# One-hot plane construction split between VectorE and ScalarE, with the row mask built in three parts

A Trainium2 kernel in raw Bass, reviewed for correctness before it was run.

## The reference

~~~python
import numpy as np
import jax
import jax.numpy as jnp
def _softmax(x, axis=-1):
    return jax.nn.softmax(x, axis=axis)
def _gelu(x):
    return jax.nn.gelu(x, approximate=True)
def _silu(x):
    return jax.nn.silu(x)
def _sigmoid(x):
    return jax.nn.sigmoid(x)
def _layernorm(x, axis=-1, eps=1e-05):
    m = jnp.mean(x, axis=axis, keepdims=True)
    v = jnp.var(x, axis=axis, keepdims=True)
    return (x - m) / jnp.sqrt(v + eps)
def _scatter_add(tgt, idx, src, axis=0):
    return tgt.at[idx].add(src)
def _segment_sum(src, seg, n):
    return jax.ops.segment_sum(src, seg, n)
kernel_name = 'mk_dlrm_tower_d1_rec_r8_2d8ee4'
def setup_inputs(seed: int=0):
    np.random.seed(seed)
    _w = jnp.asarray
    def _rec_inputs():
        import jax
        import jax.numpy as jnp
        _tk = jax.random.key(seed)
        dense_ctx = jax.random.normal(jax.random.fold_in(_tk, 190), (2048, 16), jnp.float32)
        ids = jnp.stack([jax.random.randint(jax.random.fold_in(_tk, 200 + f), (2048,), 0, v, jnp.int32) for f, v in enumerate([12500, 1250, 1250, 125000, 1000, 1250, 12500, 1000, 12500, 125000, 1000, 12500, 1250, 1000, 125000, 1000])], axis=1)
        tbl_0 = 0.05 * jax.random.normal(jax.random.fold_in(_tk, 500 + 0), (12500, 16), jnp.float32)
        tbl_1 = 0.05 * jax.random.normal(jax.random.fold_in(_tk, 500 + 1), (1250, 16), jnp.float32)
        tbl_2 = 0.05 * jax.random.normal(jax.random.fold_in(_tk, 500 + 2), (1250, 16), jnp.float32)
        tbl_3 = 0.05 * jax.random.normal(jax.random.fold_in(_tk, 500 + 3), (125000, 16), jnp.float32)
        tbl_4 = 0.05 * jax.random.normal(jax.random.fold_in(_tk, 500 + 4), (1000, 16), jnp.float32)
        tbl_5 = 0.05 * jax.random.normal(jax.random.fold_in(_tk, 500 + 5), (1250, 16), jnp.float32)
        tbl_6 = 0.05 * jax.random.normal(jax.random.fold_in(_tk, 500 + 6), (12500, 16), jnp.float32)
        tbl_7 = 0.05 * jax.random.normal(jax.random.fold_in(_tk, 500 + 7), (1000, 16), jnp.float32)
        tbl_8 = 0.05 * jax.random.normal(jax.random.fold_in(_tk, 500 + 8), (12500, 16), jnp.float32)
        tbl_9 = 0.05 * jax.random.normal(jax.random.fold_in(_tk, 500 + 9), (125000, 16), jnp.float32)
        tbl_10 = 0.05 * jax.random.normal(jax.random.fold_in(_tk, 500 + 10), (1000, 16), jnp.float32)
        tbl_11 = 0.05 * jax.random.normal(jax.random.fold_in(_tk, 500 + 11), (12500, 16), jnp.float32)
        tbl_12 = 0.05 * jax.random.normal(jax.random.fold_in(_tk, 500 + 12), (1250, 16), jnp.float32)
        tbl_13 = 0.05 * jax.random.normal(jax.random.fold_in(_tk, 500 + 13), (1000, 16), jnp.float32)
        tbl_14 = 0.05 * jax.random.normal(jax.random.fold_in(_tk, 500 + 14), (125000, 16), jnp.float32)
        tbl_15 = 0.05 * jax.random.normal(jax.random.fold_in(_tk, 500 + 15), (1000, 16), jnp.float32)
        _rk = jax.random.fold_in(_tk, 7)
        r_x0 = -0.000233584 + 0.999828 * jax.random.normal(jax.random.fold_in(_rk, 101), (2048, 39, 16), jnp.float32)
        W_top1 = 0.0606339 * jax.random.normal(jax.random.fold_in(_tk, 801), (272, 512), jnp.float32)
        W_top2 = 0.0441942 * jax.random.normal(jax.random.fold_in(_tk, 802), (512, 256), jnp.float32)
        W_top3 = 0.0625 * jax.random.normal(jax.random.fold_in(_tk, 803), (256, 1), jnp.float32)
        b_top1 = jnp.zeros((512,), jnp.float32)
        b_top2 = jnp.zeros((256,), jnp.float32)
        return (dense_ctx, ids, tbl_0, tbl_1, tbl_2, tbl_3, tbl_4, tbl_5, tbl_6, tbl_7, tbl_8, tbl_9, tbl_10, tbl_11, tbl_12, tbl_13, tbl_14, tbl_15, r_x0, W_top1, b_top1, W_top2, b_top2, W_top3)
    dense_ctx, ids, tbl_0, tbl_1, tbl_2, tbl_3, tbl_4, tbl_5, tbl_6, tbl_7, tbl_8, tbl_9, tbl_10, tbl_11, tbl_12, tbl_13, tbl_14, tbl_15, r_x0, W_top1, b_top1, W_top2, b_top2, W_top3 = _rec_inputs()
    def _L0_rec_setup():
        import jax, jax.numpy as jnp
        import numpy as np
        B, S, F, D, K = (1024, 16, 39, 16, 16)
        key = jax.random.key(seed)
        k1, k2, k3, k4, k5 = jax.random.split(key, 5)
        xl = jax.random.normal(k1, (B, S, D), dtype=jnp.float32)
        x0 = jax.random.normal(k2, (B, F, D), dtype=jnp.float32)
        w = jnp.broadcast_to(jnp.eye(D, dtype=jnp.float32), (K, D, D)) + 0.02 * jax.random.normal(k3, (K, D, D), dtype=jnp.float32)
        alpha = jnp.ones((S * F, K), dtype=jnp.float32) + 0.02 * jax.random.normal(k4, (S * F, K), dtype=jnp.float32)
        hv = jnp.ones((K, D, 1), dtype=jnp.float32) + 0.02 * jax.random.normal(k5, (K, D, 1), dtype=jnp.float32)
        return {'xl': xl, 'x0': x0, 'w': w, 'alpha': alpha, 'hv': hv}
    _L0_rec_all = _L0_rec_setup()
    _L0_rec_in = {k: v for k, v in _L0_rec_all.items() if k in ('w', 'alpha', 'hv')}
    del _L0_rec_all
    return {'dense_ctx': dense_ctx, 'ids': ids, 'tbl_0': tbl_0, 'tbl_1': tbl_1, 'tbl_2': tbl_2, 'tbl_3': tbl_3, 'tbl_4': tbl_4, 'tbl_5': tbl_5, 'tbl_6': tbl_6, 'tbl_7': tbl_7, 'tbl_8': tbl_8, 'tbl_9': tbl_9, 'tbl_10': tbl_10, 'tbl_11': tbl_11, 'tbl_12': tbl_12, 'tbl_13': tbl_13, 'tbl_14': tbl_14, 'tbl_15': tbl_15, 'r_x0': r_x0, 'W_top1': W_top1, 'b_top1': b_top1, 'W_top2': W_top2, 'b_top2': b_top2, 'W_top3': W_top3, 'L0_rec_w': _L0_rec_in['w'], 'L0_rec_alpha': _L0_rec_in['alpha'], 'L0_rec_hv': _L0_rec_in['hv']}
def reference(dense_ctx, ids, tbl_0, tbl_1, tbl_2, tbl_3, tbl_4, tbl_5, tbl_6, tbl_7, tbl_8, tbl_9, tbl_10, tbl_11, tbl_12, tbl_13, tbl_14, tbl_15, r_x0, W_top1, b_top1, W_top2, b_top2, W_top3, L0_rec_w, L0_rec_alpha, L0_rec_hv):
    import jax
    import jax.numpy as jnp
    def _L0_rec_ref(xl, x0, w, alpha, hv):
        import jax, jax.numpy as jnp
        import numpy as np
        B, S, F, D, K = (1024, 16, 39, 16, 16)
        b, s, d = xl.shape
        f = x0.shape[1]
        A = jnp.repeat(x0, s, axis=1)
        Bm = jnp.repeat(xl, f, axis=2).reshape(b, s * f, d)
        out = jnp.einsum('bnh,bnd,nk,khd,kd->bkh', A, Bm, alpha, w, hv[..., 0])
        return out
    e = jnp.stack([tbl_0[ids[:, 0]], tbl_1[ids[:, 1]], tbl_2[ids[:, 2]], tbl_3[ids[:, 3]], tbl_4[ids[:, 4]], tbl_5[ids[:, 5]], tbl_6[ids[:, 6]], tbl_7[ids[:, 7]], tbl_8[ids[:, 8]], tbl_9[ids[:, 9]], tbl_10[ids[:, 10]], tbl_11[ids[:, 11]], tbl_12[ids[:, 12]], tbl_13[ids[:, 13]], tbl_14[ids[:, 14]], tbl_15[ids[:, 15]]], axis=1)
    z = _L0_rec_ref(e, r_x0, L0_rec_w, L0_rec_alpha, L0_rec_hv)
    z = z.reshape(z.shape[0], -1)
    h = jnp.concatenate([z, dense_ctx], axis=1)
    h = jnp.maximum(h @ W_top1 + b_top1, 0.0)
    h = jnp.maximum(h @ W_top2 + b_top2, 0.0)
    y = h @ W_top3
    return y
_drawn_inputs = setup_inputs
def setup_inputs(seed=0):
    import zlib
    import numpy as np
    out = dict(_drawn_inputs(seed))
    spreads = {'b_top1': (0.0, 0.1), 'b_top2': (0.0, 0.1)}
    factors = {}
    for name, (base, spread) in spreads.items():
        noise = np.random.default_rng([zlib.crc32(name.encode()), seed]).standard_normal(out[name].shape)
        drawn = base * np.exp(spread * noise) if base else spread * noise
        out[name] = jnp.asarray(drawn.astype(out[name].dtype))
    for name, factor in factors.items():
        out[name] = (out[name] * factor).astype(out[name].dtype)
    return out
~~~

## The kernel before

This version passed the check below.

Parts that the change does not touch are left out, as marked.

~~~python
from contextlib import ExitStack
import concourse.bass as bass
from concourse import mybir
B, F, S, D, K = 2048, 39, 16, 16, 16
P = 128
HB = 256
NH = B // HB
CH = 2 * HB
NCH = B // CH
UNITS = 2 * ((F + 7) // 8)
BT = CH // P
NT = B // P
FT = (F + 7) // 8
HP = D // 2
QH = HP // 2
CW = 8
ZW = 2 * K
H1, H2 = 512, 256
VOCAB = [12500, 1250, 1250, 125000, 1000, 1250, 12500, 1000, 12500, 125000, 1000, 12500, 1250, 1000, 125000, 1000]
TP = 125
HOT = [4, 1, 2, 5, 12, 7, 10, 13, 15]
N_FIRST = 4
KT = {f: VOCAB[f] // TP for f in HOT}
KT_AT = {f: sum(KT[g] for g in HOT[:n]) for n, f in enumerate(HOT)}
KT_ALL = sum(KT.values())
PACKS = [HOT[:N_FIRST], HOT[N_FIRST:]]
TABLE_LOADS = [[(0, 112), (112, TP)], [(0, TP)]]
PACK_K = [sum(KT[f] for f in pack) for pack in PACKS]
G = 2
GROUP = {f: KT[f] // G for f in HOT}
KINDS = [[4, 7, 10, 13, 15], [1, 2, 5, 12]]
PLACES = [GROUP[fs[0]] for fs in KINDS]
OF_KIND = slice(HOT.index(KINDS[1][0]), HOT.index(KINDS[1][-1]) + 1)
assert HOT[OF_KIND] == KINDS[1] and all(GROUP[f] == PLACES[kind] for kind in range(2) for f in KINDS[kind])
MASK_ORDER = KINDS[0] + KINDS[1]
MASK_AT = {f: sum(GROUP[g] for g in MASK_ORDER[:n]) for n, f in enumerate(MASK_ORDER)}
N_MASK = sum(GROUP.values())
N_PLACES = max(PLACES)
SIZES = [(0, len(HOT), -G), (0, len(HOT), -1)]
ROUND = float(3 << 22)
# ... lines 41 to 49 left out
FRONT_FILLS = [[[1, 2], [4]], [[5]], [[7, 10, 13]], [[12], [15]]]
HALF_FILLS = [[[4, 7, 10, 13]], [[15], [1, 2]], [[5, 12]]]
FILLS = [(_n, _runs) for _n in range(8) for _runs in (FRONT_FILLS if _n == 0 else HALF_FILLS)]
FIRST_FILLS = {_n: 0 if _n == 0 else len(FRONT_FILLS) + (_n - 1) * len(HALF_FILLS) for _n in range(9)}
# ... lines 54 to 64 left out
UH = FT
UNIT_OF = [0, 1, 4, 2, 3]
FILL_OF = [0, 0, 1, 2, 2]
FILL_STEPS = [[0, 1], [2], [3, 4]]
FILL_BLOCKS = [[0, 1], [4], [2, 3]]
X_TILES = 3
STEP_TILE = [0, 0, 1, 2, 2]
LAST_STEP = [1, 2, 4]
TILE_LOADS = [1, 2, 1]
TILE_ROWS = [32, 16, 32]
TILE_AT = [0, 64, 32]
X_ROWS = sum(TILE_ROWS)
NX = 5
NPROD = 4
Y_TILES, QT = 4, 32
GATHERED = [[[f for f in fs if f not in HOT] for fs in ([0, 1, 2, 3, 4, 5, 6], [13, 14, 15], [7, 8, 9, 10, 11, 12])] for n in range(NH)]
FILL_PACK = [max([p for p, pack in enumerate(PACKS[:2]) for f in pack if f < top]) for top in (7, 16, 16)]
# ... lines 82 to 90 left out
WINDOWS = _windows()
# ... lines 92 to 94 left out
EC = max(window_start(f) for f in range(8 * FT)) + CW
assert max(window_start(f) for f in range(16)) + CW <= 7 * D and min(window_start(f) for f in range(32, F)) >= 13 * D
AT_IDENT, AT_H_MASK, AT_K_MASK, AT_ROW = 0, P, 3 * P, 3 * P + K
N_ROW = len(SIZES)
N_CONSTS = AT_ROW + N_ROW
IDS = NH * len(HOT)
STEPS = UH * NH
BEFORE = -1
PLANE_STEPS = {1: [BEFORE, BEFORE], 2: [4, 4], 3: [7, 8], **{n: [UH * (n - 1) - 4, UH * (n - 1) - 3] for n in range(4, NH)}}
PICK_STEPS = {1: [BEFORE, 2, 3], 2: [5, 5, 6], 3: [9, 10, 11], **{n: [UH * (n - 1) - 2, UH * (n - 1) - 1, UH * (n - 1)] for n in range(4, NH)}}
KEEP_STEPS = {1: [1, 2, 3], 2: [5, 6, 7], 3: [9, 10, 11], **{n: [UH * (n - 1) - 1, UH * (n - 1), UH * (n - 1) + 1] for n in range(4, NH)}}
PLANES, PICKS, KEEPS = {}, {}, {}
for _n in range(1, NH):
    for _g in range(G):
        PLANES.setdefault(PLANE_STEPS[_n][_g], []).append((_n, _g))
    for _i in range(3):
        PICKS.setdefault(PICK_STEPS[_n][_i], []).append(FIRST_FILLS[_n] + _i)
        KEEPS.setdefault(KEEP_STEPS[_n][_i], []).append(FIRST_FILLS[_n] + _i)
def planes_by(n):
    return G * (n + 2)
def kept_at(n, p):
    return 2 * p + 2 if n == 0 else FIRST_FILLS[n + 1]
PE_IDS = 1
JOBS = {BEFORE: [("ids", 0, j) for j in range(0, len(HOT), 2)]}
FIRST_JOBS = N_FIRST // 2
for _n in range(NH):
    for _t, _job in [(0, ("l1", _n, 0)), (1, ("l1", _n, 1)), (2, ("l2", _n, 0)), (4, ("l2", _n, 1)), (5, ("l3", _n, 0))][:4 + _n % 2]:
        JOBS.setdefault(min(UH * (_n + 1) + _t, STEPS), []).append(_job)
for _s in range(UH, STEPS + 1):
    JOBS.get(_s, []).sort(key=lambda job: job[1])
ALL_JOBS = [job for s in sorted(JOBS) for job in JOBS[s]]
JOB_AT = {job: n for n, job in enumerate(ALL_JOBS)}
def last_ids(n):
    return max(JOB_AT[job] for job in JOB_AT if job[:2] == ("ids", n))
CONTRACTS = {2: [0, 1], 3: [2], 4: [3], 5: [4]}
for _n in range(1, NH):
    CONTRACTS[UH * _n + 3] = [UH * _n, UH * _n + 1, UH * _n + 2]
    CONTRACTS[UH * _n + 5] = [UH * _n + 3, UH * _n + 4]
GATHERS_AFTER = [-1, 1, 2]
def x0_loads(tile):
    return sum(TILE_LOADS[was % X_TILES] for was in range(tile % NX, tile + 1, NX))
CB = 8
CW1, CX = H1 // CB, B // CB
def program(nc, t):
    fp32, bf16, fp16, i32 = mybir.dt.float32, mybir.dt.bfloat16, mybir.dt.float16, mybir.dt.int32
    ALU, ACT = mybir.AluOpType, mybir.ActivationFunctionType
    AX = mybir.AxisListType
    ctx = ExitStack()
    with ctx:
        def sb(name, shape, dt):
            return ctx.enter_context(nc.sbuf_tensor(name, shape, dt))
        def sem(name):
            return ctx.enter_context(nc.semaphore(name))
        banks = [ctx.enter_context(nc.psum_tensor(f"bank{n}", [P, 512], fp32)) for n in range(8)]
# ... lines 149 to 162 left out
        id_r = sb("id_r", [P, NT, len(HOT)], fp32)
        mask = sb("mask", [P, NT, N_MASK], fp32)
        masked = sb("masked", [P, 2, 512], fp32)
        alpha_r = sb("alpha_r", [P, 2, FT, K], fp32)
        alpha_p = sb("alpha_p", [P, FT, 3, 3 * K], bf16)
        w_hv = sb("w_hv", [P, 2, D + 1], fp32)
        v_dk = sb("v_dk", [P, 2, D], fp32)
        v_diag = sb("v_diag", [P, 2, 2 * P], fp32)
        m_w = sb("m_w", [P, UH, 2 * P], fp32)
        table = sb("table", [TP, KT_ALL, D], fp32)
        rest = sb("rest", [TP, KT_ALL, D], fp32)
        low = sb("low", [TP, KT_ALL, D], bf16)
        ids_all = sb("ids_all", [P, NT, S], i32)
        ids_half = sb("ids_half", [IDS, HB], fp16)
        pick = sb("pick", [IDS, IDS], fp16)
        ids_b = sb("ids_b", [P, 2, len(HOT), HB], fp16)
        onehot = sb("onehot", [TP, 2, G, len(HOT), HB], bf16)
        e = sb("e", [P, NT, EC], fp32)
        e_cols = sb("e_cols", [P, 2, 2, UH * P], fp32)
        x0 = sb("x0", [P, NX, HP * HB], fp32)
        warm = sb("warm", [P, 2], fp32)
        prod = sb("prod", [P, NPROD, HP * HB], fp32)
        spare = prod[:].rearrange("p a c -> p (a c)")
        n_win = FT * D // 2 * P // 2
        at_win = 2 * HP * HB
        windows_c = spare[:, at_win:at_win + n_win].bitcast(bf16).rearrange("p (g d c) -> p g d c", g=FT, d=D // 2)
        assert at_win + n_win <= NPROD * HP * HB
        def upper(of):
            return of[:].rearrange("p k d -> p (k d)").bitcast(bf16).rearrange("p (k d h) -> p k d h", d=D, h=2)[:, :, :, 1]
        parts = [upper(table), upper(rest), low[:]]
        zeros = sb("zeros", [P, 512], bf16)
# ... lines 194 to 239 left out
        v_spread = sem("v_spread")
        alpha_split = sem("alpha_split")
        alpha_rest = sem("alpha_rest")
        rest_made = [sem(f"rest_made_{p}") for p in range(2)]
        low_made = [sem(f"low_made_{p}") for p in range(2)]
        zeros_set = sem("zeros_set")
        ab_summed = sem("ab_summed")
        alpha_cleared = sem("alpha_cleared")
        ab_t_kept = sem("ab_t_kept")
        m_summed = sem("m_summed")
        m_kept = sem("m_kept")
        hot_made = sem("hot_made")
        rows_picked = sem("rows_picked")
        rows_masked = sem("rows_masked")
        rows_kept = sem("rows_kept")
        e_spread = sem("e_spread")
        win_turned = sem("win_turned")
        prod_made = sem("prod_made")
        z_summed = sem("z_summed")
        z_kept = sem("z_kept")
        t_filled = sem("t_filled")
        t_emptied = sem("t_emptied")
        N_CTX_LOADS = 4
        block = ctx.enter_context(nc.Block())
        ab_bank = [win_bank[1], win_bank[1], win_bank[2], win_bank[2], win_bank[2]]
        M_SUMS = [([0, 1], z_bank), ([4], win_bank[1]), ([2, 3], win_bank[2])]
# ... lines 266 to 272 left out
        def _(sp):
            def load_x0(tile):
                n, j = divmod(tile, X_TILES)
                row = n * X_ROWS + TILE_AT[j]
                if tile >= NX:
                    was_n, was_j = divmod(tile - NX, X_TILES)
                    sp.wait_ge(prod_made, was_n * UH + LAST_STEP[was_j] + 1)
                loads = TILE_LOADS[j]
                for i in range(loads):
                    sp.dma_start(x0[i:P:loads, tile % NX, :], t["x0"][row:row + TILE_ROWS[j], :].unsqueeze(1).to_broadcast(
                        [TILE_ROWS[j], P // (TILE_ROWS[j] * loads), HP * HB])).then_inc(in_x0[tile % NX], 16)
            def load_table(p):
                for f in PACKS[p]:
                    rows = t[f"tbl_{f}"].rearrange("(r k) d -> r (k d)", r=TP)
                    for lo, hi in TABLE_LOADS[p]:
                        sp.dma_start(table[lo:hi, KT_AT[f]:KT_AT[f] + KT[f], :].rearrange("r k d -> r (k d)"), rows[lo:hi, :]
                                     ).then_inc(in_table[p], 16)
            def load_ids(n):
                if n >= 2:
                    sp.wait_ge(hot_made, planes_by(n - 2))
                sp.dma_start(ids_b[:, n % 2, :, :].rearrange("p f b -> p (f b)"), ids_rows[n].rearrange("f b -> (f b)").unsqueeze(0)
                             .to_broadcast([P, len(HOT) * HB])).then_inc(in_ids_b[n], 16)
            def load_ctx():
                rows = t["w1_ctx"].rearrange("(r a) c -> r a c", a=CB)
                for at in (0, 32):
                    sp.dma_start(ctx_x[at:at + D, :].rearrange("r (a c) -> r a c", a=CB), rows[:, :, CW1:]).then_inc(in_ctx, 16)
                    sp.dma_start(ctx_w[at:at + D, :].rearrange("r (a c) -> r a c", a=CB), rows[:, :, 0:CW1]).then_inc(in_ctx, 16)
            def store_y(pair):
                sp.wait_ge(t_emptied, JOB_AT["l3", 2 * pair + 1, 0] + 1)
                sp.dma_start(t["out"][2 * pair:2 * pair + 2].rearrange("h (q b) -> (h q) b", q=Y_TILES // 2), y_rows[0:P:QT, pair % 2, :]
                             ).then_inc(y_stored[pair % 2], 16)
            ids = t["ids"].rearrange("(t p) f -> p t f", p=P)
            sp.dma_start(ids_all[:, 0:2, :], ids[:, 0:2, :]).then_inc(in_ids_0, 16)
            load_table(0)
            sp.dma_start(h8_mask[:], t["consts"][:, AT_H_MASK:AT_H_MASK + 2]).then_inc(in_h8, 16)
            sp.dma_start(w_hv[:], t["w_hv"].rearrange("(a p) h -> p a h", p=P)).then_inc(in_w_hv, 16)
            sp.wait_ge(ids_cast, 1)
            sp.dma_start(ids_rows[1], ids_half[1:IDS:NH, :]).then_inc(ids_stored[0], 16)
            load_table(1)
            sp.dma_start(ids_all[:, 2:, :], ids[:, 2:, :]).then_inc(in_ids, 16)
            sp.wait_ge(ids_stored[0], 16)
            load_ids(1)
            load_x0(0)
            sp.dma_start(h4_mask[:], t["consts"][0:P:2, AT_H_MASK:AT_H_MASK + 2].unsqueeze(0).to_broadcast([2, P // 2, 2])).then_inc(in_h4, 16)
            for n in range(2, NH):
                sp.dma_start(ids_rows[n], ids_half[n:IDS:NH, :]).then_inc(ids_stored[1], 16)
            sp.wait_ge(gathered[0][0], 16 * 2 * len(GATHERED[0][0]))
            load_x0(1)
            sp.wait_ge(gathered[0][1], 16 * 2 * len(GATHERED[0][1]))
            load_x0(2)
            sp.wait_ge(gathered[0][2], 16 * 2 * len(GATHERED[0][2]))
            sp.dma_start(b_w3[:], t["b_w3"]).then_inc(in_b_w3, 16)
            sp.wait_ge(ids_stored[1], 16 * (NH - 2))
            load_ids(2)
            load_x0(3)
            sp.wait_ge(prod_made, 2)
            load_ctx()
            sp.dma_start(w1_z[:], t["w1_z"].rearrange("(a p) n -> p a n", p=P)).then_inc(in_w1, 16)
            sp.wait_ge(prod_made, 4)
            load_x0(4)
            sp.dma_start(w2[:], t["w2"].rearrange("(a p) n -> p a n", p=P)).then_inc(in_w2, 16)
            load_ids(3)
            for tile in range(NX, X_TILES * NH):
# ... lines 336 to 342 left out
            for n in range(2):
                sp.wait_ge(y_stored[n], 16 * NH // 4)
        @block.gpsimd
        def _(pool):
            pool.wait_ge(in_ids_0, 16)
            for n in range(NH):
                if n == 1:
                    pool.wait_ge(in_ids, 16)
                for j in range(3):
                    if UH * (n - 1) + GATHERS_AFTER[j] > 0:
                        pool.wait_ge(prod_made, UH * (n - 1) + GATHERS_AFTER[j])
                    for f in GATHERED[n][j]:
                        for tile in range(2 * n, 2 * n + 2):
                            nc.gpsimd.indirect_dma_start(
                                out=e[:, tile, f * D:(f + 1) * D], out_offset=None, in_=t[f"tbl_{f}"][:, :],
                                in_offset=bass.IndirectOffsetOnAxis(ap=ids_all[:, tile, f:f + 1], axis=0)
                            ).then_inc(gathered[n][j], 16)
        @block.vector
        def _(dve):
            def make_plane(n, g, pack=None):
                lo, hi = (0, len(HOT)) if pack is None else (N_FIRST * pack, N_FIRST if pack == 0 else len(HOT))
                if g == 0 and n >= PE_IDS:
                    dve.wait_ge(in_ids_b[n], 16)
                elif g == 0:
                    dve.wait_ge(t_emptied, FIRST_JOBS if pack == 0 else last_ids(n) + 1)
                if g == 0 and n >= 2:
                    dve.wait_ge(rows_picked, FIRST_FILLS[n - 1])
                nc.vector.tensor_scalar(onehot[:, n % 2, g, lo:hi, :], ids_b[0:TP, n % 2, lo:hi, :],
                                        row_of[0:TP, 0:1], float(g), ALU.subtract, ALU.is_equal).then_inc(hot_made, 1)
            def mask_rows(i):
                n, fill = FILLS[i]
                dve.wait_ge(rows_picked, i + 1)
                if i in (0, FIRST_FILLS[1]):
                    dve.wait_ge(mask_made, 1 if i == 0 else 2)
                if i >= 2:
                    dve.wait_ge(rows_kept, i - 1)
                at = 0
                for fs in spans(fill):
                    cols, places_in = slice(at, at + 2 * width(fs)), width(fs) // D
                    on = bass.AP(mask, 2 * n * N_MASK + MASK_AT[fs[0]], [[NT * N_MASK, P], [N_MASK, 2], [1, places_in], [0, D]])
                    made = nc.vector.tensor_tensor(masked[:, i % 2, cols].rearrange("p (t m d) -> p t m d", t=2, d=D),
                                                   o_bank[i % 2][:, cols].rearrange("p (t m d) -> p t m d", t=2, d=D), on, ALU.mult)
                    at += 2 * width(fs)
                made.then_inc(rows_masked, 1)
            def sum_rows(i):
                n, fill = FILLS[i]
# ... lines 389 to 402 left out
            def split_table(p):
                ks = pack_slice(p)
                dve.wait_ge(in_table[p], 16 * len(TABLE_LOADS[p]) * len(PACKS[p]))
                nc.vector.tensor_tensor(rest[:, ks, :], table[:, ks, :], parts[0][:, ks, :], ALU.subtract).then_inc(rest_made[p], 1)
                dve.wait_ge(rest_made[p], 1)
                nc.vector.tensor_tensor(low[:, ks, :], rest[:, ks, :], parts[1][:, ks, :], ALU.subtract).then_inc(low_made[p], 1)
            def make_inverse():
                wide_from, wide_to = OF_KIND.start * NH, OF_KIND.stop * NH
# ... lines 411 to 414 left out
                dve.wait_ge(wide_found, 1)
                nc.vector.scalar_tensor_tensor(inverse[:], wide[:, 0:1], 1.0 / PLACES[0], wide[:, 1:2], ALU.add, ALU.add).then_inc(inverse_made, 1)
            def group_ids():
                dve.wait_ge(inverse_made, 1)
                dve.wait_ge(in_ids_hot, 16)
                nc.vector.tensor_scalar(ids_q[:], ids_hot[:], inverse[:], -0.45, ALU.mult, ALU.add).then_inc(ids_scaled, 1)
                dve.wait_ge(ids_scaled, 1)
                nc.vector.tensor_scalar(ids_half[:], ids_q[:], ROUND, -ROUND, ALU.add, ALU.add).then_inc(ids_cast, 1)
            def make_mask(at, lo, hi):
                every = [(m, KINDS[kind], first, number, apart, sum(map(len, KINDS[:kind]))) for kind, m in enumerate(PLACES)
                         for first, number, apart in runs(KINDS[kind])]
# ... lines 426 to 429 left out
                dve.wait_ge(place_made, 3 * at + 1)
                nc.vector.tensor_scalar(id_r[:, lo:hi, :], id_q[:, lo:hi, :], ROUND, -ROUND, ALU.add, ALU.add).then_inc(place_made, 1)
                dve.wait_ge(place_made, 3 * at + 2)
                for m, fs, first, number, apart, col in every:
# ... lines 434 to 438 left out
                for kind, m in enumerate(PLACES):
                    nf = len(KINDS[kind])
                    col = kind * len(KINDS[0])
                    made = nc.vector.tensor_tensor(
                        mask[:, lo:hi, MASK_AT[KINDS[kind][0]]:MASK_AT[KINDS[kind][0]] + nf * m].rearrange("p t (f m) -> p t f m", m=m),
                        id_q[:, lo:hi, col:col + nf].unsqueeze(3).to_broadcast([P, hi - lo, nf, m]),
                        places[:, 0:m].unsqueeze(1).unsqueeze(1).to_broadcast([P, hi - lo, nf, m]), ALU.is_equal)
                made.then_inc(mask_made, 1)
            nc.vector.memset(zeros[:], 0.0).then_inc(zeros_set, 1)
            nc.vector.memset(warm[:], 0.0).then_inc(warm_set, 1)
            nc.vector.memset(e[:, :, S * D:], 0.0).then_inc(padded, 1)
            nc.vector.memset(w3_col[:], 0.0).then_inc(w3_cleared, 1)
            nc.vector.memset(alpha_p[:], 0.0).then_inc(alpha_cleared, 1)
            dve.wait_ge(in_ident, 16)
            nc.vector.tensor_copy(pick[:], ident[0:IDS, 0:IDS]).then_inc(pick_made, 1)
            for place in range(N_PLACES):
                made = nc.vector.memset(places[:, place:place + 1], float(place))
            made.then_inc(places_set, 1)
            dve.wait_ge(in_small, 16)
            make_inverse()
            group_ids()
            dve.wait_ge(in_ids_0, 16)
            dve.wait_ge(places_set, 1)
            make_mask(0, 0, 2)
            dve.wait_ge(in_alpha, 16)
            dve.wait_ge(alpha_cleared, 1)
            for n in range(3):
                src = alpha[:] if n == 0 else alpha_r[:, n - 1, :, :]
                if n > 0:
                    dve.wait_ge(alpha_rest, n)
                nc.vector.tensor_copy(alpha_p[:, :, n, K:2 * K], src).then_inc(alpha_split, 1)
                if n < 2:
                    dve.wait_ge(alpha_split, n + 1)
                    nc.vector.tensor_tensor(alpha_r[:, n, :, :], src, alpha_p[:, :, n, K:2 * K], ALU.subtract).then_inc(alpha_rest, 1)
            for g in range(G):
                make_plane(0, g, 0)
            for g in range(G):
                make_plane(0, g, 1)
            split_table(0)
            dve.wait_ge(v_made, 1)
            for a in range(2):
                made = nc.vector.tensor_tensor(
                    v_diag[:, a, :].rearrange("p (g k h) -> p g k h", g=HP, k=K),
                    v_dk[:, a, :].rearrange("p (g h) -> p g h", g=HP).unsqueeze(2).to_broadcast([P, HP, K, 2]),
                    k_mask.unsqueeze(1).unsqueeze(3).to_broadcast([P, HP, K, 2]), ALU.mult)
            made.then_inc(v_spread, 1)
            split_table(1)
            mask_rows(0)
            mask_rows(1)
            sum_rows(0)
            sum_rows(1)
            dve.wait_ge(in_ids, 16)
            make_mask(1, 2, NT)
            mask_rows(2)
            mask_rows(3)
            sum_rows(2)
            sum_rows(3)
            for plane in PLANES[BEFORE]:
                make_plane(*plane)
            def multiply(s):
                n, g = divmod(s, UH)
                tile = n * X_TILES + STEP_TILE[g]
                j = FILL_OF[g]
                dve.wait_ge(in_x0[tile % NX], 16 * x0_loads(tile))
                dve.wait_ge(win_turned, fill_at(n, j) + 1)
# ... lines 504 to 507 left out
                at = FILL_STEPS[j].index(g) * HB
                nc.vector.tensor_tensor(
                    prod[:, s % NPROD, :].rearrange("p (q b) -> p q b", q=HP), x0[:, tile % NX, :].rearrange("p (q b) -> p q b", q=HP),
                    win_bank[j][:, at:at + HB].unsqueeze(1).to_broadcast([P, HP, HB]), ALU.mult).then_inc(prod_made, 1)
            for s in range(STEPS):
                multiply(s)
                for i in KEEPS.get(s, []):
                    mask_rows(i)
                for plane in PLANES.get(s, []):
                    make_plane(*plane)
                for i in KEEPS.get(s, []):
                    sum_rows(i)
                if s == 4:
                    dve.wait_ge(in_b_w3, 16)
                    dve.wait_ge(w3_cleared, 1)
                    nc.vector.tensor_copy(w3_col[:, :, 0:1], w3.unsqueeze(2)).then_inc(w3_set, 1)
        @block.scalar
        def _(act):
            def empty(job):
                kind, n, m = job
                src = t_bank[JOB_AT[job] % 2]
                act.wait_ge(t_filled, JOB_AT[job] + 1)
                if kind == "ids":
                    if n >= 2 and m == 0:
                        act.wait_ge(hot_made, planes_by(n - 2))
                    hi = min(m + 2, len(HOT))
                    made = nc.scalar.copy(ids_b[0:TP, n % 2, m:hi, :].rearrange("p f b -> p (f b)"), src[0:TP, 0:(hi - m) * HB])
                elif kind == "l1":
                    for i in range(2):
# ... lines 537 to 540 left out
                else:
                    pair = n // 2
                    if pair >= 2:
                        act.wait_ge(y_stored[pair % 2], 16 * (pair // 2))
                    made = nc.scalar.copy(y_rows[:, pair % 2, :], src[:, 0:2 * HB // Y_TILES])
                made.then_inc(t_emptied, 1)
            def spread_e(n, j):
                act.wait_ge(rows_kept, kept_at(n, FILL_PACK[j]))
                for i in range(j + 1):
                    act.wait_ge(gathered[n][i], 16 * 2 * len(GATHERED[n][i]))
                if n >= 2:
                    act.wait_ge(win_turned, fill_at(n - 2, j) + 1)
                if n == 0 and j == 1:
                    act.wait_ge(padded, 1)
                for ft in FILL_BLOCKS[j]:
                    base, inner = WINDOWS[ft]
                    for lo in range(2):
                        src = bass.AP(e, 2 * n * EC + base + inner * lo, [[NT * EC, P], [EC, 2], [13, 4], [0, 2], [1, CW]])
                        dst = bass.AP(e_cols, n % 2 * 2 * UH * P + ft * P + 2 * CW * lo,
                                      [[4 * UH * P, P], [UH * P, 2], [4 * CW, 4], [CW, 2], [1, CW]])
                        made = nc.scalar.copy(dst, src)
                made.then_inc(e_spread, 1)
            def keep_ab(ft):
                act.wait_ge(ab_summed, in_bank[ft])
                src = ab_bank[ft][:, ab_at[ft]:ab_at[ft] + P].rearrange("p (s m c) -> p s m c", s=2, c=CW)
                for a in range(2):
                    made = nc.scalar.copy(ab_t[:, :, ft * P:(ft + 1) * P].rearrange("p s (m h c) -> p s m h c", h=2, c=CW)[:, a],
                                          src[:, a].unsqueeze(2).to_broadcast([P, 8, 2, CW]))
                made.then_inc(ab_t_kept, 1)
            def keep_z(n):
                act.wait_ge(z_summed, UH * (n + 1))
                nc.scalar.copy(z_t[:, n % 2, :, :].rearrange("p a c -> p (a c)"), z_bank[:]).then_inc(z_kept, 1)
            def cut_m(n, mask):
                units, bank = M_SUMS[n]
                act.wait_ge(m_summed, n + 1)
                for h in range(2):
                    made = nc.scalar.activation(
                        m_w[:, units[0]:units[-1] + 1, :].rearrange("p u (a h) -> p (u a) h", h=2)[:, :, h],
                        bank[:, 0:len(units) * 2 * P].rearrange("p (a h) -> p a h", h=2)[:, :, h], ACT.Copy, scale=mask[:, h:h + 1])
                made.then_inc(m_kept, 1)
            act.dma_start(ids_hot[:], t["ids_t"][0:len(HOT), :].rearrange("f (n b) -> (f n) b", n=NH)).then_inc(in_ids_hot, 16)
            act.dma_start(ident, t["consts"][:, AT_IDENT:AT_IDENT + P]).then_inc(in_ident, 16)
            act.dma_start(small[:], t["consts"][:, AT_K_MASK:N_CONSTS]).then_inc(in_small, 16)
            act.dma_start(alpha[:], t["alpha"].rearrange("(g p) k -> p g k", p=P)).then_inc(in_alpha, 16)
            act.wait_ge(warm_set, 1)
            nc.scalar.activation(warm[:, 1:2], warm[:, 0:1], ACT.Identity)
            act.dma_start(windows_c[:, 0:2], t["windows_c"][:, 0:2].bitcast(bf16)).then_inc(in_win[0], 16)
            act.dma_start(windows_c[:, 2:], t["windows_c"][:, 2:].bitcast(bf16)).then_inc(in_win[1], 16)
            for job in JOBS[BEFORE]:
                empty(job)
            for ft in range(2):
                keep_ab(ft)
            act.wait_ge(in_w_hv, 16)
            for a in range(2):
                made = nc.scalar.activation(v_dk[:, a, :], w_hv[:, a, 0:D], ACT.Copy, scale=w_hv[:, a, D:D + 1])
            made.then_inc(v_made, 1)
            for ft in range(2, FT):
                keep_ab(ft)
            act.wait_ge(in_h8, 16)
            act.wait_ge(in_h4, 16)
            spread_e(0, 0)
            cut_m(0, h4_mask[:])
            cut_m(1, h8_mask[:])
            spread_e(0, 1)
            cut_m(2, h4_mask[:])
            for s in range(STEPS):
                n, g = divmod(s, UH)
                jobs = JOBS.get(s, [])
                if g == 0 and n > 1 and n % 2 == 1:
                    empty(jobs[0])
                    jobs = jobs[1:]
                if g == 0 and n > 0:
                    keep_z(n - 1)
                if g in (0, 1) and s > 0:
                    spread_e(n, g + 1)
                elif g == 3 and n + 1 < NH:
                    spread_e(n + 1, 0)
                if s == UH:
                    act.wait_ge(in_b_w3, 16)
                for job in jobs:
                    empty(job)
            keep_z(NH - 1)
            for job in JOBS[STEPS]:
                empty(job)
        @block.tensor
        def _(pe):
            def fill_t(job):
                kind, n, m = job
                at = JOB_AT[job]
                out = t_bank[at % 2]
                if at >= 2:
                    pe.wait_ge(t_emptied, at if kind == "l1" and m == 0 else at - 1)
                if kind == "ids":
                    pe.wait_ge(ids_cast, 1)
                    for f in range(m, min(m + 2, len(HOT))):
                        row = f * NH + n
                        made = nc.tensor.matmul(out[0:TP, (f - m) * HB:(f - m + 1) * HB], pick[:, row:row + 1].to_broadcast([IDS, TP]),
                                                ids_half[:], start=True, stop=True)
                elif kind == "l1":
                    if m == 0:
                        for block in range(H1 // P):
                            rows = slice(32 * (block % 2), 32 * (block % 2) + D)
                            nc.tensor.matmul(t_bank[(at + block) % 2][:, block // 2 * HB:(block // 2 + 1) * HB],
                                             ctx_w[rows, block * P:(block + 1) * P], ctx_x[rows, n * HB:(n + 1) * HB],
                                             start=block < 2, stop=False, skip_group_check=True)
                        pe.wait_ge(z_kept, n + 1)
                    for i in range(2):
                        w = slice((m + 2 * i) * P, (m + 2 * i + 1) * P)
# ... lines 649 to 651 left out
                elif kind == "l2":
                    for k in (0, 2, 1, 3):
                        if m == 0:
                            pe.wait_ge(t_emptied, JOB_AT["l1", n, k % 2] + 1)
                        made = nc.tensor.matmul(out[:, 0:HB], w2[:, k, m * P:(m + 1) * P], h1[:, k, :], start=k == 0, stop=k == 3)
                else:
                    yw = 2 * HB // Y_TILES
                    if n == 1:
                        pe.wait_ge(w3_set, 1)
                    for k in range(H2 // P):
                        pe.wait_ge(t_emptied, JOB_AT["l2", n, k] + 1)
                        for q in range(Y_TILES):
                            made = nc.tensor.matmul(out[q * QT:(q + 1) * QT, 0:yw], w3_col[:, k, :], h2[:, k, q * yw:(q + 1) * yw],
                                                    start=k == 0, stop=k == H2 // P - 1)
                made.then_inc(t_filled, 1)
            def pick_rows(i):
                n, fill = FILLS[i]
                if n == 0:
                    pe.wait_ge(hot_made, G if i < 2 else 2 * G)
                else:
                    pe.wait_ge(hot_made, planes_by(n))
                if i >= 2:
                    pe.wait_ge(rows_masked, i - 1)
                at, first = 0, True
                for fs in spans(fill):
                    for tile in range(2):
                        for f in fs:
                            m = GROUP[f]
                            for g in range(G):
                                for part in range(3):
                                    made = nc.tensor.matmul(o_bank[i % 2][:, at:at + m * D], onehot[:, n % 2, g, HOT.index(f), tile * P:(tile + 1) * P],
                                                            parts[part][:, KT_AT[f] + g * m:KT_AT[f] + (g + 1) * m, :], start=first,
                                                            stop=g == G - 1 and part == 2, skip_group_check=True)
                                    first = False
                            at += m * D
                made.then_inc(rows_picked, 1)
            def turn_windows(n, j):
                if n == 0 and j > 0:
                    pe.wait_ge(m_kept, 2 if j == 1 else 3)
                if n > 0:
                    pe.wait_ge(prod_made, UH * (n - 1) + FILL_STEPS[j][-1] + 1)
                pe.wait_ge(e_spread, fill_at(n, j) + 1)
                at = FILL_BLOCKS[j][0] * P
                for i in range(len(FILL_STEPS[j])):
# ... lines 696 to 702 left out
            def contract(s):
                n, g = divmod(s, UH)
                if g == 0 and n > 0:
                    pe.wait_ge(z_kept, n)
                if n == 0 and g in (0, 2, 3):
                    pe.wait_ge(m_kept, 1 if g == 0 else 2 if g == 2 else 3)
                pe.wait_ge(prod_made, s + 1)
                for hp in range(HP):
                    a, q = divmod(hp, QH)
# ... lines 712 to 724 left out
            def sum_m(n):
# ... lines 726 to 733 left out
                made.then_inc(m_summed, 1)
            pe.wait_ge(zeros_set, 1)
            for _ in range(6):
                nc.tensor.matmul(win_bank[0][:], zeros[:, 0:P], zeros[:], start=True, stop=True)
            pe.wait_ge(pick_made, 1)
            for job in JOBS[BEFORE]:
                fill_t(job)
            pe.wait_ge(alpha_split, 3)
            pe.wait_ge(in_win[0], 16)
            sum_ab(0)
            sum_ab(1)
            pe.wait_ge(low_made[0], 1)
            pick_rows(0)
            pick_rows(1)
            pe.wait_ge(in_win[1], 16)
            for ft in range(2, FT):
                sum_ab(ft)
            pe.wait_ge(low_made[1], 1)
            pick_rows(2)
            pick_rows(3)
            pe.wait_ge(in_ident, 16)
            turn_windows(0, 0)
            pe.wait_ge(v_spread, 1)
            pe.wait_ge(ab_t_kept, FT)
            sum_m(0)
            for i in PICKS[BEFORE]:
# ... lines 760 to 762 left out
            for s in range(STEPS):
# ... lines 764 to 789 left out
                if s == UH:
                    for i in fills:
                        pick_rows(i)
                    turn_windows(n, 1)
                    pe.wait_ge(in_ctx, 16 * N_CTX_LOADS)
                    pe.wait_ge(in_w1, 16)
                if s == UH + 2:
                    pe.wait_ge(in_w2, 16)
                for job in JOBS.get(s, []):
                    if job[0] != "l3":
# ... lines 800 to 822 left out
def kernel(**inputs):
# ... lines 824 to 845 left out
    t = {name.removesuffix("_dram"): nc.dram_tensor(name, value.shape, mybir.dt.from_np(value.dtype), kind="ExternalInput").ap()
         for name, value in arrays.items()}
    t["ids_half"] = nc.dram_tensor("ids_half_dram", (S, B), mybir.dt.float16).ap()
    t["w1_ctx_parts"] = nc.dram_tensor("w1_ctx_parts_dram", (3, D, CB, CW1 + CX), mybir.dt.bfloat16).ap()
    out = nc.dram_tensor("out_dram", (B, 1), mybir.dt.float32, kind="ExternalOutput").ap()
# ... lines 851 to 854 left out
~~~

## The change

The change takes work off VectorE. For every half-batch from 1 on, the second one-hot plane (g = 1) is built on ScalarE as Relu(1 − |2r + 1 − id|), with an intermediate `apart` buffer and its own semaphores, while VectorE keeps plane 0. The long mask build for tiles 2 to 15 is also split. Only tiles 2 and 3 are made before the main loop, and tiles 4 to 15 are made inside it, so that the first products start sooner.

~~~diff
--- before.py
+++ after.py
@@ -109,10 +109,13 @@
         PLANES.setdefault(PLANE_STEPS[_n][_g], []).append((_n, _g))
     for _i in range(3):
         PICKS.setdefault(PICK_STEPS[_n][_i], []).append(FIRST_FILLS[_n] + _i)
         KEEPS.setdefault(KEEP_STEPS[_n][_i], []).append(FIRST_FILLS[_n] + _i)
+ACT_PLANES = 1
 def planes_by(n):
-    return G * (n + 2)
+    return G * (min(n, ACT_PLANES - 1) + 2) + max(n - ACT_PLANES + 1, 0)
+def act_planes_by(n):
+    return max(n - ACT_PLANES + 1, 0)
 def kept_at(n, p):
     return 2 * p + 2 if n == 0 else FIRST_FILLS[n + 1]
 PE_IDS = 1
 JOBS = {BEFORE: [("ids", 0, j) for j in range(0, len(HOT), 2)]}
@@ -175,8 +178,11 @@
         ids_all = sb("ids_all", [P, NT, S], i32)
         ids_half = sb("ids_half", [IDS, HB], fp16)
         pick = sb("pick", [IDS, IDS], fp16)
         ids_b = sb("ids_b", [P, 2, len(HOT), HB], fp16)
+        apart = sb("apart", [TP, len(HOT), HB], fp16)
+        next_row = sb("next_row", [P, 1], fp32)
+        one = sb("one", [P, 1], fp32)
         onehot = sb("onehot", [TP, 2, G, len(HOT), HB], bf16)
         e = sb("e", [P, NT, EC], fp32)
         e_cols = sb("e_cols", [P, 2, 2, UH * P], fp32)
         x0 = sb("x0", [P, NX, HP * HB], fp32)
@@ -248,8 +254,11 @@
         ab_t_kept = sem("ab_t_kept")
         m_summed = sem("m_summed")
         m_kept = sem("m_kept")
         hot_made = sem("hot_made")
+        apart_made = sem("apart_made")
+        hot_made_act = sem("hot_made_act")
+        row_set = sem("row_set")
         rows_picked = sem("rows_picked")
         rows_masked = sem("rows_masked")
         rows_kept = sem("rows_kept")
         e_spread = sem("e_spread")
@@ -289,8 +298,10 @@
                                      ).then_inc(in_table[p], 16)
             def load_ids(n):
                 if n >= 2:
                     sp.wait_ge(hot_made, planes_by(n - 2))
+                    if n - 2 >= ACT_PLANES:
+                        sp.wait_ge(apart_made, act_planes_by(n - 2))
                 sp.dma_start(ids_b[:, n % 2, :, :].rearrange("p f b -> p (f b)"), ids_rows[n].rearrange("f b -> (f b)").unsqueeze(0)
                              .to_broadcast([P, len(HOT) * HB])).then_inc(in_ids_b[n], 16)
             def load_ctx():
                 rows = t["w1_ctx"].rearrange("(r a) c -> r a c", a=CB)
@@ -364,17 +375,19 @@
                 if g == 0 and n >= PE_IDS:
                     dve.wait_ge(in_ids_b[n], 16)
                 elif g == 0:
                     dve.wait_ge(t_emptied, FIRST_JOBS if pack == 0 else last_ids(n) + 1)
+                if g == 1 and n >= ACT_PLANES:
+                    return
                 if g == 0 and n >= 2:
                     dve.wait_ge(rows_picked, FIRST_FILLS[n - 1])
                 nc.vector.tensor_scalar(onehot[:, n % 2, g, lo:hi, :], ids_b[0:TP, n % 2, lo:hi, :],
                                         row_of[0:TP, 0:1], float(g), ALU.subtract, ALU.is_equal).then_inc(hot_made, 1)
             def mask_rows(i):
                 n, fill = FILLS[i]
                 dve.wait_ge(rows_picked, i + 1)
-                if i in (0, FIRST_FILLS[1]):
-                    dve.wait_ge(mask_made, 1 if i == 0 else 2)
+                if i in FIRST_FILLS.values() and n <= 2:
+                    dve.wait_ge(mask_made, n + 1)
                 if i >= 2:
                     dve.wait_ge(rows_kept, i - 1)
                 at = 0
                 for fs in spans(fill):
@@ -453,9 +466,11 @@
             nc.vector.tensor_copy(pick[:], ident[0:IDS, 0:IDS]).then_inc(pick_made, 1)
             for place in range(N_PLACES):
                 made = nc.vector.memset(places[:, place:place + 1], float(place))
             made.then_inc(places_set, 1)
+            nc.vector.memset(one[:], 1.0)
             dve.wait_ge(in_small, 16)
+            nc.vector.tensor_scalar(next_row[:], row_of[:, 0:1], 1.0, None, ALU.add).then_inc(row_set, 1)
             make_inverse()
             group_ids()
             dve.wait_ge(in_ids_0, 16)
             dve.wait_ge(places_set, 1)
@@ -487,9 +502,9 @@
             mask_rows(1)
             sum_rows(0)
             sum_rows(1)
             dve.wait_ge(in_ids, 16)
-            make_mask(1, 2, NT)
+            make_mask(1, 2, 4)
             mask_rows(2)
             mask_rows(3)
             sum_rows(2)
             sum_rows(3)
@@ -516,8 +531,10 @@
                 for plane in PLANES.get(s, []):
                     make_plane(*plane)
                 for i in KEEPS.get(s, []):
                     sum_rows(i)
+                if s == 5:
+                    make_mask(2, 4, NT)
                 if s == 4:
                     dve.wait_ge(in_b_w3, 16)
                     dve.wait_ge(w3_cleared, 1)
                     nc.vector.tensor_copy(w3_col[:, :, 0:1], w3.unsqueeze(2)).then_inc(w3_set, 1)
@@ -559,8 +576,18 @@
                         dst = bass.AP(e_cols, n % 2 * 2 * UH * P + ft * P + 2 * CW * lo,
                                       [[4 * UH * P, P], [UH * P, 2], [4 * CW, 4], [CW, 2], [1, CW]])
                         made = nc.scalar.copy(dst, src)
                 made.then_inc(e_spread, 1)
+            def find_apart(n):
+                act.wait_ge(in_ids_b[n], 16)
+                if n == ACT_PLANES:
+                    act.wait_ge(row_set, 1)
+                nc.scalar.activation(apart[:], ids_b[0:TP, n % 2, :, :], ACT.Abs, bias=next_row[0:TP, :], scale=-1.0).then_inc(apart_made, 1)
+            def make_plane(n):
+                act.wait_ge(apart_made, act_planes_by(n))
+                if n >= 2:
+                    act.wait_ge(rows_picked, FIRST_FILLS[n - 1])
+                nc.scalar.activation(onehot[:, n % 2, 1, :, :], apart[:], ACT.Relu, bias=one[0:TP, :], scale=-1.0).then_inc(hot_made_act, 1)
             def keep_ab(ft):
                 act.wait_ge(ab_summed, in_bank[ft])
                 src = ab_bank[ft][:, ab_at[ft]:ab_at[ft] + P].rearrange("p (s m c) -> p s m c", s=2, c=CW)
                 for a in range(2):
@@ -598,9 +625,11 @@
                 keep_ab(ft)
             act.wait_ge(in_h8, 16)
             act.wait_ge(in_h4, 16)
             spread_e(0, 0)
+            find_apart(1)
             cut_m(0, h4_mask[:])
+            make_plane(1)
             cut_m(1, h8_mask[:])
             spread_e(0, 1)
             cut_m(2, h4_mask[:])
             for s in range(STEPS):
@@ -614,8 +643,13 @@
                 if g in (0, 1) and s > 0:
                     spread_e(n, g + 1)
                 elif g == 3 and n + 1 < NH:
                     spread_e(n + 1, 0)
+                for plane_n, plane_g in PLANES.get(s, []):
+                    if plane_g == 0:
+                        find_apart(plane_n)
+                    else:
+                        make_plane(plane_n)
                 if s == UH:
                     act.wait_ge(in_b_w3, 16)
                 for job in jobs:
                     empty(job)
@@ -669,8 +703,10 @@
                 if n == 0:
                     pe.wait_ge(hot_made, G if i < 2 else 2 * G)
                 else:
                     pe.wait_ge(hot_made, planes_by(n))
+                    if n >= ACT_PLANES:
+                        pe.wait_ge(hot_made_act, act_planes_by(n))
                 if i >= 2:
                     pe.wait_ge(rows_masked, i - 1)
                 at, first = 0, True
                 for fs in spans(fill):
~~~

## The check

The check is the build for the chip, then a run in the instruction-level simulator with its race detector on. The run must end, and the outputs must be finite and agree with the reference within bounds. The ways it can end:

A. it passes
B. a data race: two accesses to the same memory (SBUF, PSUM or DRAM) that nothing orders, a PSUM bank conflict among them
C. a semaphore race: a wait that different increments can meet, or an increment or clear that is not ordered with a wait and can change what the wait sees
D. deadlock or hang: instructions wait on each other for ever, whether the build finds the cycle, the simulator stops, or the run times out
E. NaN or inf turns up in an output or on the way
F. wrong values: finite, but they differ from the reference by more than the check allows
G. a read of memory that was never written or still holds another tile's data, or an access out of bounds
H. the build refuses the kernel: no space, an operand or instruction that the hardware rules do not allow, or a check of the builder such as low-precision accumulation
I. the chip stops the program with an error

## The review, before the run

**Mask build against its first reader (least trusted).** `mask_made` rises by one per `make_mask` call, through the single `made.then_inc(mask_made, 1)` after the loop over kinds. Calls 0 and 1 run before the step loop, so the count is 2 when `for s in range(STEPS)` begins. The third call is `if s == 5: make_mask(2, 4, NT)`, and it stands after that step's keeps.

The reader is now `if i in FIRST_FILLS.values() and n <= 2: dve.wait_ge(mask_made, n + 1)`. There are 4 fills for half 0 and 3 for each later half, so `FIRST_FILLS` is {0: 0, 1: 4, 2: 7, ...}. Fill 7 therefore belongs to n = 2 and waits for `mask_made >= 3`.

`KEEP_STEPS` has `2: [5, 6, 7]`, so `KEEPS[5] = [7]`. At s = 5 VectorE runs `multiply(5)`, then `mask_rows(7)`, then the planes, then `sum_rows(7)`, and only then `make_mask(2, 4, NT)`. The wait for 3 stands in VectorE's own stream ahead of the only instruction that can raise the count from 2 to 3. No other engine increments `mask_made` in the code shown. VectorE stops there for good.

The other engines follow. `prod_made` stays at 6, so PE's `contract(6)` can never pass its wait for 7. `pick_rows(9)` wants `rows_masked >= 8` and gets 7. ScalarE's `spread_e(2, 0)` wants `rows_kept >= 10` and gets 7. Calling `make_mask(2, ...)` at s = 4, or anywhere ahead of step 5's `mask_rows`, would break the cycle. The wait itself is right, since without it fill 7 would read unwritten mask tiles 4 and 5.

**Plane counts.** VectorE increments `hot_made` four times for n = 0 and once per later n. `planes_by(n)` gives 4 + n, which matches. `act_planes_by(n)` gives n, which matches one `apart_made` and one `hot_made_act` per half from 1. Safe.

**`ids_b` reuse.** `load_ids(n)` waits for both readers of half n − 2: `hot_made` at `planes_by(n - 2)`, and `apart_made` when n − 2 ≥ 1. Safe.

**`apart`.** It has one buffer. `make_plane(n)` waits on `apart_made` for the read after write. Before `find_apart(2)` at s = 4, ScalarE has run `spread_e(1, 0)` at s = 3. That waits for `rows_kept >= 7`, which needs picks that themselves waited on `hot_made_act`. The overwrite is ordered.

**`onehot` plane 1.** PE waits on `hot_made_act` as well as `hot_made`. ScalarE waits for `rows_picked >= FIRST_FILLS[n - 1]` before overwriting a slot that half n − 2 used. Safe.

**`one` and `next_row`.** Both are written by VectorE, and `row_set` is attached to the later instruction. ScalarE waits for `row_set` at n = 1, before it uses either. Safe, on the same pattern as the `places` memsets.

**Numerics.** `row_of` column 0 must be 2r, as VectorE's subtract and is_equal imply. Ids after grouping are at most 249 and differences are small integers, exact in fp16. Relu(1 − d) is exactly 1 or 0 in bf16. Safe.

**Names and space.** `apart` inside `make_mask` is local to that function and does not rebind the SBUF tensor. The new buffer costs 9 · 256 · 2 = 4608 bytes per partition, and a rough sum of the visible buffers leaves room. `Abs` and `Relu` are cheap fillers present in every table set, by the Trainium skill's "ScalarE: Activation LUTs".

**`place_made` with at = 2.** The visible waits are `3 * at + 1` and `3 * at + 2`, and they scale with the call number. The narrower lo:hi ranges fit [P, NT, ...]. Safe.

**ScalarE order at the front.** `find_apart(1)` needs `load_ids(1)`, which depends only on `ids_cast` and the store. It adds no cycle.

Chances: A 2%, B 1.5%, C 0.5%, D 93%, E 0.5%, F 0.5%, G 0.5%, H 1%, I 0.5%.

Forecast: D.

## The result

The version deadlocked.

~~~text
DeadlockException: Deadlock detected!
simulate(): machine quiescent with 44 timeline(s) still parked — deadlock:
  core 0 I-1053: parked on SemWait { wait: SyncWait { sync_type: semaphore, id: 195, ant_name: Some("t_filled"), wait_mode: sem_ge_imm, wait_value: Some(7), wait_reg: None }, receive_overhead_ns: 8 }
  core 0 I-1054: parked on DeviceAcquire { device: Engine { engine: Activation, component: WAIT_STAGE }, role: OTHER, parts: DeviceParts { mask: 65535, mode: 0 } }
  core 0 I-1056: parked on DeviceAcquire { device: Engine { engine: Activation, component: WAIT_STAGE }, role: OTHER, parts: DeviceParts { mask: 65535, mode: 0 } }
  core 0 I-1058: parked on DeviceAcquire { device: Engine { engine: Activation, component: WAIT_STAGE }, role: OTHER, parts: DeviceParts { mask: 65535, mode: 0 } }
  core 0 I-1061: parked on DeviceAcquire { device: Engine { engine: Activation, component: WAIT_STAGE }, role: OTHER, parts: DeviceParts { mask: 65535, mode: 0 } }
  core 0 I-113: parked on SemWait { wait: SyncWait { sync_type: semaphore, id: 192, ant_name: Some("prod_made"), wait_mode: sem_ge_imm, wait_value: Some(7), wait_reg: None }, receive_overhead_ns: 0 }
  core 0 I-1884: parked on DeviceAcquire { device: Engine { engine: PE, component: WAIT_STAGE }, role: OTHER, parts: DeviceParts { mask: 65535, mode: 0 } }
  core 0 I-1884: parked on SemWait { wait: SyncWait { sync_type: semaphore, id: 188, ant_name: Some("rows_masked"), wait_mode: sem_ge_imm, wait_value: Some(8), wait_reg: None }, receive_overhead_ns: 29 }
  core 0 I-1885: parked on DeviceAcquire { device: Engine { engine: PE, component: WAIT_STAGE }, role: OTHER, parts: DeviceParts { mask: 65535, mode: 0 } }
  core 0 I-1886: parked on DeviceAcquire { device: Engine { engine: PE, component: WAIT_STAGE }, role: OTHER, parts: DeviceParts { mask: 65535, mode: 0 } }
  core 0 I-1887: parked on DeviceAcquire { device: Engine { engine: PE, component: WAIT_STAGE }, role: OTHER, parts: DeviceParts { mask: 65535, mode: 0 } }
  core 0 I-1888: parked on DeviceAcquire { device: Engine { engine: PE, component: WAIT_STAGE }, role: OTHER, parts: DeviceParts { mask: 65535, mode: 0 } }
  core 0 I-1889: parked on DeviceAcquire { device: Engine { engine: PE, component: WAIT_STAGE }, role: OTHER, parts: DeviceParts { mask: 65535, mode: 0 } }
  core 0 I-1890: parked on DeviceAcquire { device: Engine { engine: PE, component: WAIT_STAGE }, role: OTHER, parts: DeviceParts { mask: 65535, mode: 0 } }
[cut]
~~~

## The repair

A later version passed the same check. Against the failing version:

~~~diff
--- before.py
+++ after.py
@@ -520,26 +520,26 @@
                     dve.wait_ge(z_summed, s - NPROD + 1)
                 elif s > 1:
                     dve.wait_ge(ab_summed, FT)
                 at = FILL_STEPS[j].index(g) * HB
                 nc.vector.tensor_tensor(
                     prod[:, s % NPROD, :].rearrange("p (q b) -> p q b", q=HP), x0[:, tile % NX, :].rearrange("p (q b) -> p q b", q=HP),
                     win_bank[j][:, at:at + HB].unsqueeze(1).to_broadcast([P, HP, HB]), ALU.mult).then_inc(prod_made, 1)
             for s in range(STEPS):
                 multiply(s)
+                if s == 5:
+                    make_mask(2, 4, NT)
                 for i in KEEPS.get(s, []):
                     mask_rows(i)
                 for plane in PLANES.get(s, []):
                     make_plane(*plane)
                 for i in KEEPS.get(s, []):
                     sum_rows(i)
-                if s == 5:
-                    make_mask(2, 4, NT)
                 if s == 4:
                     dve.wait_ge(in_b_w3, 16)
                     dve.wait_ge(w3_cleared, 1)
                     nc.vector.tensor_copy(w3_col[:, :, 0:1], w3.unsqueeze(2)).then_inc(w3_set, 1)
         @block.scalar
         def _(act):
             def empty(job):
                 kind, n, m = job
                 src = t_bank[JOB_AT[job] % 2]
~~~

## Which parts matter

Each of these was run through the same check:

- only the part of the repair at lines 529 to 529 (from `for i in KEEPS.get(s, []):`) of the failing version: failed with a data race ("RaceCondition: Single-core race (core 0) / READ(id_q) without proper synchronization with prior op WRITE(id_q) which is DVE instruction #97, but this READ is only synchronized with DVE instructions through #95. / Prior Instruction I-706 : DVE TensorScalarPtr out=[dt.float32@id_q_set+36:[[144, 128], [9, 12], [1, 4]]] in=[dt.int32@ids_all_set+68:[[256, 128], [16, 12], [3, 4]], 0.25, -0.45] op0=AluOpType.mult reverse0=False op1=AluOpType.add reverse1=False apply_transpose=False is_tensor_scalar_addr=False is_scalar_tensor_tensor=False is_tensor_tensor_scan=")
- only the part of the repair at lines 535 to 536 (from `if s == 5:`) of the failing version: deadlocked, as before

## Why

**The fault.** VectorE waits for a semaphore count that only a later instruction in its own stream can bring about.

In the step loop the code order at s = 5 is as follows:
1. `multiply(5)` runs.
2. `mask_rows(7)` runs, because `KEEP_STEPS` has `2: [5, 6, 7]` and `FIRST_FILLS[2]` is 4 + 3 = 7. This is the waiter.
3. No plane is due, since `PLANE_STEPS` names no step 5.
4. `sum_rows(7)` runs.
5. `if s == 5:` / `make_mask(2, 4, NT)` runs. This is the holder.

Each `make_mask` call ends in one `made.then_inc(mask_made, 1)`. Two calls precede the loop, so the count is 2. Fill 7 has n = 2, so `dve.wait_ge(mask_made, n + 1)` asks for 3. The third increment stands three places behind the wait, and VectorE never reaches it.

The printed parks follow by counting:
- **`rows_masked` 8.** Fills 0 to 6 give 7. `PICK_STEPS` puts fills 7 and 8 at step 5 and fill 9 at step 6. `pick_rows(9)` waits for `i - 1` = 8, so PE stops there (I-1884).
- **`t_filled` 7.** The five `ids` jobs take places 0 to 4, `("l1", 0, 0)` is 5 and `("l1", 0, 1)` is 6. ScalarE empties the last one at s = 6 and waits for 7 (I-1053). PE is parked before filling it.
- **`prod_made` 7.** `multiply(5)` is the sixth product, and `multiply(6)` never runs. PE's `turn_windows(2, 0)` and `contract(6)` ask for 7 too, but they come after the `pick_rows(9)` where PE is parked. Outside PE, two visible waits ask for 7: GpSimd's gathers for n = 2, j = 2 (5 + 2), and `load_x0(8)`, whose buffer's earlier tile 3 has its last use at step 6, which never runs. The text does not say which of them I-113 is.

VectorE's own wait on `mask_made` is not among the printed lines; the list is cut.

**The repair.** The call moves ahead of the keeps of step 5. By the time fill 7 waits, `make_mask(2, 4, NT)` has been issued, and its increment needs nothing behind the wait. The wait itself is unchanged, and the mask is built before it is read, so this is a cure and not a silenced check.

**The parts.** Both halves of the move are needed.
- Removing the late call alone leaves no third increment at all, and the run deadlocked as before.
- Adding the early call alone leaves two calls with `at` = 2. The run then failed with a race on `id_q` and not with a deadlock. The reported write covers tiles 4 to 15: `id_q` offset 36 is 4 · 9, and `ids_all` offset 68 is 4 · 16 + 4. In the second call, waits such as `dve.wait_ge(place_made, 3 * at + 1)` are already met by the first call's increments, so they order nothing. The single early call passes, so the race comes from the repeated call.

The ScalarE planes, `apart`, the new semaphores and the changed wait in `mask_rows` all remain in the version that passed and are not the fault.

**Not settled.** Parts of `make_mask` are left out, so the exact read in the race is not identified. An earlier call, such as at s = 4, was not run.

## On a chip

It would hang a chip too: the wait stands ahead of the only increment that can meet it, in one in-order VectorE stream. The Trainium skill, "Debugging Trainium Hangs", gives unsatisfiable semaphore waits as a usual cause of kernel hangs, with the execute ending in a timeout. This rests on the code and that page; no chip run is shown.

## The review in hindsight

The forecast and the cause were both right. The deciding step was to put a number to the new wait, `mask_made >= 3` at fill 7, and then list VectorE's own order at s = 5: "`multiply(5)`, then `mask_rows(7)`, then the planes, then `sum_rows(7)`, and only then `make_mask(2, 4, NT)`". The prediction "`pick_rows(9)` wants `rows_masked >= 8` and gets 7" matches the wait for 8 in the tool text. The suggested place, ahead of step 5's `mask_rows`, is where the repair put the call.

Two of the waits it names for how the stop spreads can indeed never be met, but they are not where the engines park. For ScalarE it names `spread_e(2, 0)`, but that call comes at s = 8 (n = 1, g = 3). ScalarE meets `empty(("l1", 0, 1))` at s = 6 first and parks on `t_filled` 7. It also names PE's `contract(6)`, which `CONTRACTS` places at step 8, after PE has already parked in `pick_rows(9)`. Walking `JOBS` and `CONTRACTS` up to the stopping step would have shown both. Neither changes the cause.

## What to carry to other kernels

When a long set-up call is split and one piece moves into a loop, place that piece and its first reader in the order of the stream that runs both, at the exact trip. A semaphore wait that only a later instruction of the same in-order stream can meet never ends, and the part of the tool's list that is at hand may show only the engines stalled behind it. Here the call had to be moved and not duplicated: its inner waits are for absolute counts set by the call number, so a repeat with the same number finds them already met and they order nothing.
